# A change to a kernel

A Trainium2 kernel in raw Bass. Each change is traced through the code before it is run; then its result is given, and at the end why.

## The inputs

From the reference program:

~~~python
kernel_name = 'mk_vit_tower_cls_d1_tok_img256_r4_f965d7'
~~~

The reference program's inputs, by name, type and shape:

~~~text
x: float32 [32, 64, 64, 3]
cls_tok: float32 [1, 1, 64]
L0_tok_fc0_w: float32 [3, 32]
L0_tok_fc0_b: float32 [32]
L0_tok_sw0: float32 [32, 32, 20, 20]
L0_tok_cw0: float32 [32, 32]
L0_tok_cb0: float32 [32]
L0_tok_sw1: float32 [32, 32, 20, 20]
L0_tok_cw1: float32 [32, 32]
L0_tok_cb1: float32 [32]
L0_tok_sw2: float32 [32, 32, 20, 20]
L0_tok_cw2: float32 [32, 32]
L0_tok_cb2: float32 [32]
L0_tok_sw3: float32 [32, 32, 20, 20]
L0_tok_cw3: float32 [32, 32]
L0_tok_cb3: float32 [32]
L0_tok_fc1_w: float32 [32, 64]
L0_tok_fc1_b: float32 [64]
L0_tok_fc2_w: float32 [64, 1]
L0_tok_fc2_b: float32 [1]
L0_attn_w_qkv: float32 [64, 192]
L0_attn_b_qkv: float32 [192]
L0_attn_w_proj: float32 [64, 64]
L0_attn_b_proj: float32 [64]
L0_ffn_gate_w: float32 [64, 64]
L0_ffn_lattice_weights: float32 [64, 64, 64]
L0_ffn_out_w: float32 [64, 64]
L0_ffn_out_b: float32 [64]
L0_ffn_ln_g: float32 [64]
L0_ffn_ln_b: float32 [64]
~~~

## The kernel

This version passes the check below. Parts that the changes do not touch are left out, as marked.

~~~python
from contextlib import ExitStack
import concourse.bass as bass
from concourse import mybir
NIMG, GRID, CH, MODES, LAYERS = 32, 64, 32, 20, 4
FC = 64
RI = 2
B4 = 4
NG = 4
GIMG = B4 * NG
PASSES = NIMG // GIMG
PIX = GRID * GRID
BANK = 512
KYG = MODES // B4
KXD = MODES // B4
MIXB = KYG * KXD
KOUT = RI * MODES
Q = 32
OCT = 8
NOCT = GIMG // OCT
ROUNDS = GIMG // 2
SPW = KYG * KOUT
N_MIX = (MIXB + 3) // 4
SETS = 2
RING = 5
SLOT = [0, 1, 2, 3, 4]
LAST = MODES - B4
FB = 4
EXPAND_AT = 4
BIAS = CH
DH0 = CH + 1
EH0 = DH0 + KOUT
TABLE = EH0 + 4 * Q
TOK = GRID + 1
HEADS, HD = 8, 8
EXPERTS, TOPK = 64, 6
RADIUS = 32
EH = EXPERTS // 2
EPS = 1e-5
NT = NIMG * TOK
BC = 4
NC = NIMG // BC
CT = BC * TOK
NZ = 5
ZT = NT // NZ
VH = HD + 1
LW = EXPERTS + 2
SENTINEL = -3.0e38
LB = 8
LK = NIMG // LB
PAIRS = EXPERTS // 2
PROJECT_AT = [(k + 2) * PAIRS + 8 + 2 * i for k in range(LK - 1) for i in range(LB // BC)]
ADD_AT = [n + 2 for n in PROJECT_AT]
CENTRE_AT = [(k + 2) * PAIRS + 14 for k in range(LK - 1)]
FINISH_AT = [(k + 2) * PAIRS + 20 for k in range(LK - 1)]
ZR = 6
LN_STEP = 13
SELECTED = EXPERTS // 16
LAG = 3
TAIL_LOADS = 13
CONST_LOADS = 8
F32, BF16 = mybir.dt.float32, mybir.dt.bfloat16
ALU = mybir.AluOpType
ACT = mybir.ActivationFunctionType
AX = mybir.AxisListType
class Count:
    def __init__(self, sem, per_turn, unit=1, credit=0):
        self.sem, self.stride, self.unit, self.credit = sem, per_turn * unit, unit, credit
class Steps:
    def __init__(self, eng):
        self.eng, self.turn = eng, 0
    def wait(self, count, done):
        value = self.turn * count.stride + done * count.unit + count.credit
        if value > 0:
            self.eng.wait_ge(count.sem, value)
    def next(self):
        self.turn += 1
def vit_kernel(nc, coords_w, coords_c, expand0, fc0_t, tables, spec_w, fc1_w, fc1_b, fc2_w, fc2_b,
# ... lines 78 to 81 left out
    with ctx:
        def sb(name, shape, dt=F32):
            return ctx.enter_context(nc.sbuf_tensor(name, shape, dt))
        def sem(name):
            return ctx.enter_context(nc.semaphore(name))
        X = sb("X", [128, NG, B4, 4, 4, GRID])
        XC = sb("XC", [128, GIMG, 2, GRID])
        WORK = sb("WORK", [128, 2 * 5120])
        SPEC = sb("SPEC", [128, KYG, MODES, RI * GIMG])
        SW = sb("SW", [128, RING, B4, MODES * CH])
        MIXED = sb("MIXED", [128, MIXB * 128])
# ... lines 93 to 95 left out
        XP = work[:, 0:4096].rearrange("p (s h u c v) -> p s h u c v", s=4, h=2, c=CH, v=2)
        Z = [work[:, at:at + 1024].rearrange("p (y c v) -> p y c v", c=CH, v=2) for at in (8192, 9216, 6144, 7168)]
        COORDS = work[:, 8192:10240].rearrange("p (s h u c v) -> p s h u c v", s=NOCT, h=2, c=CH, v=2)
        ZC = work[:, 0:2048].rearrange("p (s y c v) -> p s y c v", s=NOCT, c=CH, v=2)
        G = work[:, 0:8192].rearrange("p (s b h o v) -> p s b h o v", s=2, b=B4, o=CH, v=2)
        MODE = [m.rearrange("p (y k o) -> p y k o", y=2, o=2 * CH)
                for m in (work[:, 8192:8192 + 2 * MODES * CH], spec_mem[:, 0:2 * MODES * CH])]
        FH = work[:, 4096:8192].rearrange("p (r n) -> p r n", n=BANK)
        HO = work[:, 8192:10240].rearrange("p (a b) -> p a b", a=4)
        DW = sb("DW", [128, 2, 2 * Q])
        EW = sb("EW", [128, 3 * GRID])
        ident = sb("ident", [128, 128])
        TABLES = sb("TABLES", [128, LAYERS, TABLE])
# ... lines 109 to 115 left out
        WQKVZ, WP = sb("WQKV", [128, 3 * GRID]), sb("WP", [GRID, GRID])
        WQKV = WQKVZ[0:GRID]
        BQK, BV, BP = sb("BQK", [GRID, 2]), sb("BV", [TOK, GRID]), sb("BP", [TOK, GRID])
        GATE, WO, OB = sb("GATE", [GRID, EXPERTS]), sb("WO", [128, GRID]), sb("OB", [TOK, GRID])
        LNG, LNB = sb("LNG", [TOK, GRID]), sb("LNB", [TOK, GRID])
        HM = sb("HM", [GRID, HEADS])
        OUTSIDE = sb("OUTSIDE", [TOK, TOK])
        BAND4 = sb("BAND4", [TOK, 4 * TOK])
        T1 = work[:, 0:5120].rearrange("p (s a b) -> p s a b", s=2, a=KOUT)
        TR = work[:, 5120:10240].rearrange("p (r a b c) -> p r a b c", r=2, a=B4, b=MODES)
        PSALL = ctx.enter_context(nc.psum_tensor("PSALL", [128, 8, BANK], F32))
        PS = [PSALL[:, i, :] for i in range(8)]
# ... lines 128 to 130 left out
        NF = GIMG * FB // 2
# ... lines 132 to 134 left out
        mix_full, mix_ready = Count(sem("mix_full"), N_MIX), Count(sem("mix_ready"), N_MIX)
        piece_used = Count(sem("weights_piece_used"), KYG, credit=KYG - 1)
# ... lines 137 to 148 left out
        ho_out = Count(sem("hidden_stored"), NG, unit=128)
        arena = X[:].rearrange("p g b q c w -> p (g b q c w)")
        H = arena[0:TOK, 0:2048].rearrange("p (b d) -> p b d", b=NIMG)
        Y = arena[0:TOK, 2048:6144].rearrange("p (b t d) -> p b t d", b=NIMG, t=2)
        TMP = arena[0:TOK, 6144:8192].rearrange("p (b d) -> p b d", b=NIMG)
        YT = arena[:, 8192:8192 + NT]
        QTW = arena[:, 10272:10272 + NT + 128]
        QT = QTW[0:GRID, 0:NT]
        KT = arena[0:GRID, 12352:12352 + NT]
        V = T1[0:TOK, 0].rearrange("p a b -> p (a b)")[:, 0:NIMG * HEADS * VH].rearrange("p (b h e) -> p b h e", b=NIMG, h=HEADS)
        VZ = T1[:, 0].rearrange("p a b -> p (a b)")
        O = T1[0:TOK, 1].rearrange("p a b -> p (a b)")[:, 0:2048].rearrange("p (b d) -> p b d", b=NIMG)
        modes_mem = TR.rearrange("p r a b c -> p (r a b c)")
        KMZ = modes_mem[:, 0:2 * HEADS * CT].rearrange("p (r h t) -> p r h t", r=2, h=HEADS)
        KM = KMZ[0:GRID]
        sw_mem = SW[:].rearrange("p a b c -> p (a b c)")
        HT = HEADS * TOK
        PR = sw_mem[0:TOK, 0:4 * HT].rearrange("p (r h t) -> p r h t", r=4, h=HEADS)
        PTZ = sw_mem[:, 4 * HT:6 * HT].rearrange("p (r h t) -> p r h t", r=2, h=HEADS)
        PT = PTZ[0:TOK]
        NV = TMP
        OT = MIXED[0:GRID, 0:2 * CT].rearrange("p (r t) -> p r t", r=2)
        LG = arena[0:TOK, 12352:12352 + NIMG * LW].rearrange("p (b e) -> p b e", b=NIMG)
        LR = MIXED[0:TOK, 0:NIMG * LW].rearrange("p (b e) -> p b e", b=NIMG)
        SC = arena[0:TOK, 10272:10272 + NIMG * EXPERTS].rearrange("p (b e) -> p b e", b=NIMG)
        SC3 = work[0:TOK, 0:NIMG * 6 * EH].rearrange("p (b g t e) -> p g b t e", b=NIMG, g=2, t=3)
        ZX = modes_mem[:, NT:NT + ZR * ZT].rearrange("p (r t) -> p r t", r=ZR)
        LT = modes_mem[:, 0:NT]
        PARTS3 = [sw_mem[:, g * NT // 2:(g + 1) * NT // 2].bitcast(BF16) for g in range(2)]
        REST = [sw_mem[:, at:at + NT] for at in (6 * HT + 1024, 6 * HT + 1024 + NT)]
        WE = spec_mem[:, 0:EXPERTS // 2 * GRID].rearrange("p (e d) -> p e d", d=GRID)
        SEL = sw_mem[:, 6 * HT:6 * HT + 1024].bitcast(BF16).rearrange("p (e n) -> p e n", n=128)
        SQ = T1[0:TOK].rearrange("p s a b -> p (s a b)")[:, 0:NIMG * GRID].rearrange("p (b d) -> p b d", b=NIMG)
        M8 = spec_mem[0:TOK, 2560:2560 + NIMG * 8].rearrange("p (b e) -> p b e", b=NIMG)
        smx = sb("smx", [TOK, NIMG, HEADS])
        emx = sb("emx", [TOK, NIMG, HEADS])
        rden = sb("rden", [TOK, NIMG, HEADS])
        st = sb("st", [TOK, 4, NIMG])
        h_in, last_h_in, tail_w = sem("tokens_loaded"), sem("last_tokens_loaded"), sem("tail_weights_loaded")
        middle_h_in, wide_zeroed, keys_clear = sem("middle_tokens_loaded"), sem("qkv_rows_zeroed"), sem("keys_place_clear")
        hidden_tokens = hid_scr.rearrange("p g b (h w) -> h (p g b) w", w=GRID)
        keys_zeroed, probs_zeroed = sem("lower_keys_zeroed"), sem("lower_probabilities_zeroed")
        we_in, sel_ready, zeros_set = sem("expert_weights_loaded"), sem("selector_ready"), sem("part_zeros_set")
        nv_full, nv_ready, em_ready, nw_ready = sem("outside_full"), sem("outside_ready"), sem("exp_max_ready"), sem("outside_weighed")
        ones_set = sem("ones_set")
        high_ready, rest_ready, mid_ready, lo_ready = sem("high_ready"), sem("rest_ready"), sem("middle_ready"), sem("low_ready")
        dve_step = sem("dve_step")
        var_ready, dev_ready = sem("variance_ready"), sem("deviation_ready")
        centred, squared, y_ready = sem("centred"), sem("squared"), sem("layernorm_ready")
        hb_ready, hl_ready, ob_ready = sem("residual_and_bias_ready"), sem("residual_and_shift_ready"), sem("output_bias_ready")
        sum_ready, mean_ready, square_sum_ready = sem("sums_ready"), sem("means_ready"), sem("square_sums_ready")
        inverse_ready, half_ready = sem("inverse_deviations_ready"), sem("first_half_normalized")
# ... lines 201 to 218 left out
        SPR = [PSALL[:, 2 * i:2 * i + 2, 0:4 * TOK] for i in range(2)]
        PTP = PSALL[:, 4:6, 0:4 * TOK]
        def straight(eng, i):
            at = 64 * (i // 2) + RI * LAST
            eng.dma_start(MODE[0][at:at + RI * B4, i % 2].rearrange("p k o -> p (k o)"),
                          MIXED[NG * i:128:GIMG, LAST // B4 * MODES * CH:]).then_inc(straight_in.sem, 16)
        def tail_sync(sp):
            sp.dma_start(H[1:TOK, NIMG - B4:], hidden_tokens[:, NIMG - B4:]).then_inc(last_h_in, 16)
            sp.dma_start(WE, w_expert).then_inc(we_in, 16)
            for k in range(LK):
                a = slice(k * LB, (k + 1) * LB)
                if k < LK - 1:
                    sp.wait_ge(out_ready, k + 1)
                else:
                    sp.wait_ge(last_ready, 1)
                sp.dma_start(out.rearrange("b t d -> t b d")[:, a], TMP[:, a]).then_inc(out_stored, 16)
            sp.wait_ge(out_stored, 16 * LK)
        def tail_tensor(pe):
            pe.wait_ge(tail_w, 16 * TAIL_LOADS)
            pe.wait_ge(wide_zeroed, 1)
            def transposes(c, src, width, dst, full):
                for i in range(BC):
                    m = pe.transpose(dst[0:width, i * TOK:(i + 1) * TOK], src(c * BC + i), ident[0:TOK, 0:TOK])
                m.then_inc(full, 1)
            def qkv(c):
                pe.wait_ge(yt_ready, c + 1)
                x = YT[:, c * CT:(c + 1) * CT]
                if c:
                    pe.wait_ge(q_ready, c)
                pe.matmul(PS[2][:, 0:CT], WQKVZ[:, 0:2 * GRID], x, start=True, stop=True).then_inc(q_full, 1)
                if c:
                    pe.wait_ge(k_ready, c)
                pe.matmul(PS[3][:, 0:CT], WQKVZ[:, GRID:3 * GRID], x, start=True, stop=True).then_inc(k_full, 1)
                if c:
                    pe.wait_ge(v_ready, c)
                for i in range(BC):
                    b = c * BC + i
                    m = pe.matmul(PS[4][0:TOK, i * GRID:(i + 1) * GRID], YT[0:GRID, b * TOK:(b + 1) * TOK],
                                  WQKV[:, 2 * GRID:3 * GRID], start=True, stop=True)
                m.then_inc(v_full, 1)
            def outside_sums(c):
                pe.wait_ge(v_ready, c + 1)
                if c >= 2:
                    pe.wait_ge(nv_ready, c - 1)
                pe.matmul(PS[5 + c % 2][0:TOK, 0:BC * GRID].rearrange("p (b h e) -> p b h e", b=BC, h=HEADS), OUTSIDE[:],
                          V[:, c * BC:(c + 1) * BC, :, 0:HD], start=True, stop=True).then_inc(nv_full, 1)
            for c in range(NC + 2):
                if c < NC:
                    pe.wait_ge(y_ready, c * BC // LB + 1)
                    if c >= 2:
                        pe.wait_ge(yt_ready, c - 1)
                    transposes(c, lambda b: Y[:, b, 0, :], GRID, PS[c % 2], yt_full)
                if 1 <= c <= NC:
                    qkv(c - 1)
                if c >= 2:
                    outside_sums(c - 2)
            def scores(b):
                if b == 0:
                    pe.wait_ge(q_ready, NC)
                    pe.wait_ge(k_ready, NC)
                    pe.wait_ge(v_ready, NC)
                    pe.wait_ge(yt_ready, NC)
                    pe.wait_ge(nv_ready, NC)
                    pe.wait_ge(ones_set, 1)
                if b % BC == 0:
                    pe.wait_ge(km_ready, HEADS * (b // BC + 1))
                if b == 0:
                    pe.wait_ge(keys_zeroed, 1)
                    pe.wait_ge(probs_zeroed, 1)
                    for i in range(4):
                        pe.matmul(SPR[0][:, 0, :], ident[:], KMZ[:, 0, 0:4, 0:TOK], start=True, stop=True)
                if b >= 2:
                    pe.wait_ge(s_ready, b - 1)
                for hf in range(2):
                    m = pe.matmul(SPR[b % 2][:, hf, :], QTW[:, b * TOK:b * TOK + 128],
                                  KMZ[:, b // BC % 2, 4 * hf:4 * hf + 4, b % BC * TOK:(b % BC + 1) * TOK],
                                  start=True, stop=True)
                m.then_inc(s_full, 1)
            def turn_probs(b):
                pe.wait_ge(exp_ready, b + 1)
                if b:
                    pe.wait_ge(pt_ready, b)
                for h in range(HEADS):
                    m = pe.transpose(PTP[0:TOK, h // 4, h % 4 * TOK:(h % 4 + 1) * TOK], PR[:, b % 4, h, :],
                                     ident[0:TOK, 0:TOK])
                m.then_inc(pt_full, 1)
            def values(b):
                pe.wait_ge(pt_ready, b + 1)
                if b % BC == 0 and b:
                    pe.wait_ge(o_ready, b // BC)
                for h in range(HEADS):
                    at, v = (b % BC * HEADS + h) * VH, (b * HEADS + h) * VH
                    m = pe.matmul(PS[6][0:TOK, at:at + HEADS * VH], PTZ[:, b % 2, h, :], VZ[:, v:v + HEADS * VH],
                                  start=True, stop=True)
                m.then_inc(o_full, 1)
            def turn_attended(c):
                pe.wait_ge(o_ready, c + 1)
                if c:
                    pe.wait_ge(pj_ready, c)
                transposes(c, lambda b: O[:, b, :], GRID, PS[7], ot_full)
            def project(c):
                pe.wait_ge(ot_ready, c + 1)
                for i in range(BC):
                    m = pe.matmul(PS[7][0:TOK, i * GRID:(i + 1) * GRID], OT[:, c % 2, i * TOK:(i + 1) * TOK], WP[:],
                                  start=True, stop=True)
                m.then_inc(pj_full, 1)
# ... lines 325 to 361 left out
            def broadcast(n):
                z, ep = n // PAIRS, n % PAIRS
                if ep == 0:
                    pe.wait_ge(lo_ready, 2 * -(-(z + 1) * ZT // CT))
                if n >= 4:
                    pe.wait_ge(zx_ready, n - 3)
                pe.matmul(PS[n % 4][:, 0:ZT], SEL[:, ep % (EH // 2), :], PARTS3[2 * ep // EH][:, z * ZT:(z + 1) * ZT],
                          start=True, stop=True).then_inc(bc_full, 1)
            def expert_products(n):
                z, ep = n // PAIRS, n % PAIRS
                pe.wait_ge(zx_ready, n + 2)
                if ep == 0 and z >= 2:
                    pe.wait_ge(lt_ready, z - 1)
                for i in range(2):
                    m = pe.matmul(PS[4 + z % 2][64 * i:64 * i + GRID, 0:ZT], WE[:, ep + i, :], ZX[:, (n + i) % ZR, :],
                                  start=(ep == 0), stop=(ep == PAIRS - 2), tile_position=(0, 64 * i), skip_group_check=True)
                m.then_inc(zx_used, 1)
            def output_projection(c):
                pe.wait_ge(lt_ready, -(-(c + 1) * CT // ZT))
                if c == 0:
                    pe.wait_ge(rest_ready, 2 * NC)
                if c >= 2:
                    pe.wait_ge(f_ready, c - 1)
                for i in range(BC):
                    b = c * BC + i
                    m = pe.matmul(PS[6 + c % 2][0:TOK, i * GRID:(i + 1) * GRID], LT[:, b * TOK:(b + 1) * TOK], WO[:],
                                  start=True, stop=True)
                m.then_inc(f_full, 1)
# ... lines 390 to 399 left out
        def tail_scalar(act):
            act.wait_ge(tail_w, 16 * TAIL_LOADS)
            def feature_rows(c, rows, done):
                act.wait_ge(yt_full, done + c + 1)
                nc.scalar.copy(YT[0:rows, c * CT:(c + 1) * CT], PS[c % 2][0:rows, 0:CT]).then_inc(yt_ready, 1)
            def deviation(n, k):
                a = slice(k * LB, (k + 1) * LB)
                act.wait_ge(var_ready, n * LK + k + 1)
                nc.scalar.activation(st[:, 2, a], st[:, 1, a], ACT.Sqrt).then_inc(dev_ready, 1)
            def mask_keys(c, heads):
                for h in heads:
                    nc.scalar.activation(KM[:, c % 2, h, :], KT[:, c * CT:(c + 1) * CT], ACT.Copy,
                                         scale=HM[:, h:h + 1]).then_inc(km_ready, 1)
            for k in range(LK - 1):
                deviation(0, k)
            feature_rows(0, GRID, 0)
            for c in range(NC):
                if c == 3:
                    deviation(0, LK - 1)
                    act.wait_ge(keys_clear, 1)
                    act.wait_ge(k_ready, 1)
                if c >= 4:
                    mask_keys(0, range(2 * (c - 4), 2 * (c - 3)))
                if c + 1 < NC:
                    feature_rows(c + 1, GRID, 0)
                act.wait_ge(q_full, c + 1)
                nc.scalar.activation(QT[:, c * CT:(c + 1) * CT], PS[2][0:GRID, 0:CT], ACT.Identity, bias=BQK[:, 0:1]
                                     ).then_inc(q_ready, 1)
                act.wait_ge(k_full, c + 1)
                nc.scalar.activation(KT[:, c * CT:(c + 1) * CT], PS[3][0:GRID, 0:CT], ACT.Identity, bias=BQK[:, 1:2]
                                     ).then_inc(k_ready, 1)
                if c:
# ... lines 432 to 457 left out
            def exp_logits(k):
                a = slice(k * LB, (k + 1) * LB)
                act.wait_ge(le_ready, k + 1)
                nc.scalar.activation(SC[:, a], SC[:, a], ACT.Exp).then_inc(lx_ready, 1)
# ... lines 462 to 472 left out
            def high_part(c):
                for g in range(2):
                    act.wait_ge(st_full, 2 * c + g + 1)
                    nc.scalar.copy(PARTS3[g][0:3 * EH, c * CT:(c + 1) * CT], PS[6 + g][0:3 * EH, 0:CT]).then_inc(high_ready, 1)
            def middle_part(c):
                for g in range(2):
                    act.wait_ge(rest_ready, 2 * c + g + 1)
                    for r in (EH, 2 * EH):
                        m = nc.scalar.copy(PARTS3[g][r:r + EH, c * CT:(c + 1) * CT], REST[g][r:r + EH, c * CT:(c + 1) * CT])
                    m.then_inc(mid_ready, 1)
# ... lines 483 to 495 left out
        def outside_sums_out(act, c):
            act.wait_ge(nv_full, c + 1)
            nc.scalar.copy(NV[:, c * BC:(c + 1) * BC, :], PS[5 + c % 2][0:TOK, 0:BC * GRID].rearrange("p (b d) -> p b d", b=BC)
                           ).then_inc(nv_ready, 1)
        def turn_out(act, c):
            act.wait_ge(ot_full, c + 1)
            nc.scalar.copy(OT[:, c % 2, :], PS[7][0:GRID, 0:CT]).then_inc(ot_ready, 1)
        def tail_pool(pool):
            pool.wait_ge(tail_w, 16 * TAIL_LOADS)
            def square(n, k):
                a = slice(k * LB, (k + 1) * LB)
                pool.wait_ge(centred, n * LK + k + 1)
                nc.gpsimd.tensor_tensor(Y[:, a, 1, :] if n < 2 else SQ[:, a], TMP[:, a], TMP[:, a], ALU.mult).then_inc(squared, 1)
            for k in range(LK - 1):
                square(0, k)
            pool.wait_ge(squared, LK - 1)
            pool.wait_ge(ho_out.sem, PASSES * ho_out.stride)
            pool.sem_inc(keys_clear, 1)
            nc.gpsimd.memset(KMZ[GRID:128], 0.0).then_inc(keys_zeroed, 1)
            pool.wait_ge(keys_zeroed, 1)
            nc.gpsimd.memset(PTZ[GRID:128], 0.0).then_inc(probs_zeroed, 1)
            pool.wait_ge(probs_zeroed, 1)
            square(0, LK - 1)
            def residual_and_bias(k):
                a = slice(k * LB, (k + 1) * LB)
                nc.gpsimd.tensor_tensor(H[:, a], H[:, a], BP[:].unsqueeze(1).broadcast_to([TOK, LB, GRID]), ALU.add).then_inc(hb_ready, 1)
            def weigh_outside(c):
                a = slice(c * BC, (c + 1) * BC)
                pool.wait_ge(em_ready, c + 1)
                nc.gpsimd.tensor_tensor(NV[:, a].rearrange("p b (h e) -> p (b h) e", h=HEADS),
                                        NV[:, a].rearrange("p b (h e) -> p (b h) e", h=HEADS),
                                        emx[:, a].rearrange("p b h -> p (b h)").unsqueeze(2).broadcast_to([TOK, BC * HEADS, HD]),
                                        ALU.mult).then_inc(nw_ready, 1)
            pool.wait_ge(nv_ready, NC)
            for i in range(LN_STEP + LK * LB):
                if i < NIMG:
                    pool.wait_ge(max_ready, i + 1)
                    nc.gpsimd.tensor_tensor(PR[:, i % 4], PR[:, i % 4],
                                            smx[:, i, :].unsqueeze(2).broadcast_to([TOK, HEADS, TOK]),
                                            ALU.subtract).then_inc(sub_ready, 1)
                if i < 3 * SELECTED:
                    r, e = EH * (i // SELECTED), i % SELECTED * 8
                    pool.wait_ge(sub_ready, i + 1)
                    nc.gpsimd.tensor_copy(SEL[r:r + EH].rearrange("p a n -> p (a n)").rearrange("p (e n) -> p e n", e=EH)[:, e:e + 8],
                                          ident[r:r + EH, r + e:r + e + 8].unsqueeze(2).broadcast_to([EH, 8, GRID])
                                          ).then_inc(sel_ready, 1)
                    pool.wait_ge(sel_ready, i + 1)
                if i == 3 * SELECTED:
                    pool.wait_ge(sub_ready, i + 1)
                    nc.gpsimd.memset(SEL[3 * EH:128], 0.0).then_inc(sel_ready, 1)
                    pool.wait_ge(sel_ready, i + 1)
                if i < NIMG and i % LB == 5:
                    residual_and_bias(i // LB)
# ... lines 549 to 552 left out
            for k in range(LK):
                a = slice(k * LB, (k + 1) * LB)
                pool.wait_ge(chosen, k + 1)
                pool.wait_ge(lx_ready, k + 1)
                nc.gpsimd.tensor_tensor(SC[:, a], SC[:, a], TMP[:, a], ALU.mult).then_inc(weighed, 1)
            pool.wait_ge(weighed, LK)
            for g in range(2):
                nc.gpsimd.memset(PARTS3[g][3 * EH:128], 0.0).then_inc(zeros_set, 1)
                pool.wait_ge(zeros_set, g + 1)
            for c in range(NC):
                t = slice(c * CT, (c + 1) * CT)
                for g in range(2):
                    pool.wait_ge(mid_ready, 2 * c + g + 1)
                    low = PARTS3[g][2 * EH:3 * EH, t]
                    nc.gpsimd.tensor_tensor(low, REST[g][2 * EH:3 * EH, t], low, ALU.subtract).then_inc(lo_ready, 1)
            pool.wait_ge(lo_ready, 2 * NC)
            whole = [TOK, NIMG, GRID]
            nc.gpsimd.tensor_tensor(H, H, LNB[:].unsqueeze(1).broadcast_to(whole), ALU.add).then_inc(hl_ready, 1)
            nc.gpsimd.tensor_tensor(SC, Y[:, :, 0, :], OB[:].unsqueeze(1).broadcast_to(whole), ALU.add).then_inc(ob_ready, 1)
            pool.wait_ge(hl_ready, 1)
            for k in range(LK):
                square(2, k)
                if k < LK - 1:
                    a = slice(k * LB, (k + 1) * LB)
                    pool.wait_ge(ln_ready, k + 1)
                    nc.gpsimd.tensor_tensor(TMP[:, a], TMP[:, a], LNG[:].unsqueeze(1).broadcast_to([TOK, LB, GRID]), ALU.mult
                                            ).then_inc(scaled, 1)
                    pool.wait_ge(scaled, k + 1)
                    nc.gpsimd.tensor_tensor(TMP[:, a], TMP[:, a], H[:, a], ALU.add).then_inc(out_ready, 1)
        def tail_vector(dve):
            steps = [0]
            def link(ins):
                steps[0] += 1
                ins.then_inc(dve_step, 1)
                dve.wait_ge(dve_step, steps[0])
            def over(x, n=LB):
                return x.unsqueeze(2).broadcast_to([TOK, n, GRID])
            def rows(x, n):
                return x.unsqueeze(1).broadcast_to([TOK, n, GRID])
            def centre(src, k):
                a = slice(k * LB, (k + 1) * LB)
                link(nc.vector.reduce_sum(st[:, 0, a], src[:, a], AX.X))
                link(nc.vector.tensor_scalar(st[:, 0, a], st[:, 0, a], 1.0 / GRID, None, ALU.mult))
                nc.vector.tensor_tensor(TMP[:, a], src[:, a], over(st[:, 0, a]), ALU.subtract).then_inc(centred, 1)
            def variances(squares, n, k):
                a = slice(k * LB, (k + 1) * LB)
                dve.wait_ge(squared, n * LK + k + 1)
                link(nc.vector.reduce_sum(st[:, 1, a], squares[:, a], AX.X))
                nc.vector.tensor_scalar(st[:, 1, a], st[:, 1, a], 1.0 / GRID, EPS, ALU.mult, ALU.add).then_inc(var_ready, 1)
            def deviations(n, k):
                a = slice(k * LB, (k + 1) * LB)
                dve.wait_ge(dev_ready, n * LK + k + 1)
                link(nc.vector.reciprocal(st[:, 3, a], st[:, 2, a]))
                return a
            def first_norm(k):
                a = deviations(0, k)
                nc.vector.tensor_tensor(Y[:, a, 0, :], TMP[:, a], over(st[:, 3, a]), ALU.mult).then_inc(y_ready, 1)
            def in_head(m):
                if m in (9, 10):
                    if m == 9:
                        dve.wait_ge(fc1_full.sem, fc1_full.stride + GIMG)
                        dve.wait_ge(h_in, 32)
                    centre(H, m - 9)
                if m in (11, 12):
                    variances(Y[:, :, 1, :], 0, m - 11)
                if m == 15:
                    dve.wait_ge(middle_h_in, 16)
                    centre(H, 2)
            def tail():
# ... lines 622 to 638 left out
                def attended(c):
                    a = slice(c * BC, (c + 1) * BC)
                    heads = lambda x: x.rearrange("p b (h e) -> p (b h) e", h=HEADS)
                    sums = PS[6][0:TOK, 0:BC * HEADS * VH].rearrange("p (n e) -> p n e", e=VH)
                    inverse = rden[:, a, :].rearrange("p b h -> p (b h)")
                    dve.wait_ge(o_full, (c + 1) * BC)
                    nc.vector.reciprocal(inverse.unsqueeze(2), sums[:, :, HD:VH])
                    dve.wait_ge(nw_ready, c + 1)
                    link(nc.vector.tensor_tensor(heads(O[:, a, :]), sums[:, :, 0:HD], heads(NV[:, a, :]), ALU.subtract))
                    nc.vector.tensor_tensor(heads(O[:, a, :]), heads(O[:, a, :]),
                                            inverse.unsqueeze(2).broadcast_to([TOK, BC * HEADS, HD]), ALU.mult).then_inc(o_ready, 1)
                def residual(c):
                    a = slice(c * BC, (c + 1) * BC)
                    dve.wait_ge(pj_full, c + 1)
                    dve.wait_ge(hb_ready, c * BC // LB + 1)
                    nc.vector.tensor_tensor(H[:, a, :], PS[7][0:TOK, 0:BC * GRID].rearrange("p (b d) -> p b d", b=BC),
                                            H[:, a, :], ALU.add).then_inc(pj_ready, 1)
                for i in range(LN_STEP + LK * LB + 3):
# ... lines 657 to 669 left out
                    if i >= LN_STEP:
# ... lines 671 to 681 left out
                        if k < LK and step == 5:
                            dve.wait_ge(squared, LK + k + 1)
                            nc.vector.reduce_sum(st[:, 1, a], Y[:, a, 1, :], AX.X).then_inc(square_sum_ready, 1)
                        if k < LK and step == 6:
# ... lines 686 to 711 left out
                def expert_scores(k):
                    a = slice(k * LB, (k + 1) * LB)
                    dve.wait_ge(weighed, k + 1)
                    link(nc.vector.reduce_sum(st[:, 0, a], SC[:, a], AX.X))
                    link(nc.vector.reciprocal(st[:, 3, a], st[:, 0, a]))
                    for g in range(2):
                        thrice = [TOK, LB, 3, EH]
                        nc.vector.tensor_tensor(SC3[:, g, a], SC[:, a, g * EH:(g + 1) * EH].unsqueeze(2).broadcast_to(thrice),
                                                st[:, 3, a].unsqueeze(2).unsqueeze(3).broadcast_to(thrice), ALU.mult).then_inc(sc_ready, 1)
                def rest(k):
                    for c in range(k * LB // BC, (k + 1) * LB // BC):
                        t = slice(c * CT, (c + 1) * CT)
                        for g in range(2):
                            dve.wait_ge(high_ready, 2 * c + g + 1)
                            nc.vector.tensor_tensor(REST[g][0:3 * EH, t], PS[6 + g][0:3 * EH, 0:CT], PARTS3[g][0:3 * EH, t], ALU.subtract
                                                    ).then_inc(rest_ready, 1)
# ... lines 728 to 734 left out
                F = SC
                def add_projection(c):
                    a = slice(c * BC, (c + 1) * BC)
                    if c == 0:
                        dve.wait_ge(ob_ready, 1)
                    dve.wait_ge(f_full, c + 1)
                    nc.vector.tensor_tensor(F[:, a, :], PS[6 + c % 2][0:TOK, 0:BC * GRID].rearrange("p (b d) -> p b d", b=BC),
                                            F[:, a, :], ALU.add).then_inc(f_ready, 1)
                def centre_last(k):
                    dve.wait_ge(f_ready, (k + 1) * LB // BC)
                    centre(F, k)
                def finish_last(k):
                    variances(SQ, 2, k)
                    a = deviations(2, k)
                    nc.vector.tensor_tensor(TMP[:, a], TMP[:, a], over(st[:, 3, a]), ALU.mult).then_inc(ln_ready, 1)
# ... lines 750 to 773 left out
        def _(sp):
            def load_coords(p):
                sp.dma_start(COORDS.rearrange("p s h u c v -> p (s h u c v)"), coords_w[p]).then_inc(xw_in.sem, 16)
                sp.dma_start(XC[:].rearrange("p b c w -> p (b c w)"), coords_c[p]).then_inc(xc_in.sem, 16)
# ... lines 778 to 785 left out
            def load_piece(kxd, layer):
                slot = SLOT[kxd]
                if slot in SLOT[:kxd]:
                    turn.wait(piece_used, SLOT.index(slot) + 1)
                else:
                    turn.wait(piece_used, -SLOT[::-1].index(slot))
                for j in range(B4):
                    r = 64 * (j // 2) + j % 2
                    sp.dma_start(pieces[slot][r:64 * (j // 2) + 64:2, j, :],
                                 spec_w[layer, kxd, j]
                                 ).then_inc(piece_in[slot].sem, 16)
            def load_modes(n, rows, count):
                for x in range(2):
                    sp.dma_start(MODE[n % 2][64 * x:64 * x + rows].rearrange("p y k o -> p y (k o)"),
                                 spec_scr[n].rearrange("x (s i) m -> (x s) i m", i=B4)[0:rows, 2 * x:2 * x + 2]).then_inc(count.sem, 16)
# ... lines 801 to 819 left out
            def load_pieces(l):
                for kxd in range(RING):
                    load_piece(kxd, l)
# ... lines 823 to 850 left out
        def _(pe):
# ... lines 852 to 857 left out
            def dft_columns(banks, pixels):
                for i in range(2):
                    for h in range(2):
                        for j in range(2):
                            for p in range(4):
                                m = pe.matmul(banks[p][64 * j:64 * j + 64, 256 * i:256 * i + 256], DW[Q * p:Q * p + Q, h, :],
                                              pixels[Q * p:Q * p + Q, i, h, 4 * j:4 * j + 4].rearrange("p u c v -> p c u v"),
                                              start=(h == 0), stop=(h == 1), skip_group_check=True, tile_position=(Q * p, 64 * j))
                return m
            def columns(r):
                cols.wait(xp_ready, 2 * r + 2)
                if r == 1:
                    turn.wait(x_ready, 0)
                elif r:
                    cols.wait(z_ready, 2 * r)
                s = 2 * r % 4
                dft_columns(w_bank if r else PS[4:8], XP[:, s:s + 2]).then_inc(c_full.sem, 1)
            def dft_rows(l, bank, at, z):
                for kyg in range(KYG):
                    m = pe.matmul(bank[:, at + kyg * KOUT:at + kyg * KOUT + 128],
                                  z[:, 2 * kyg:2 * kyg + 2].rearrange("p y c v -> p (y c v)"), TABLES[:, l, DH0:DH0 + 128],
                                  start=True, stop=True)
                return m
            def rows(l, k):
                r = k // 2
                cols.wait(z_ready, max(k + 1, 2))
                if k % 2 == 0:
                    if r < 2:
                        turn.wait(g_ready, 0)
                    else:
                        turn.wait(sp_ready, r - 1)
                m = dft_rows(l, spec_bank[r % 2], k % 2 * SPW, Z[k % 4])
                if k % 2:
                    m.then_inc(sp_full.sem, 1)
            def forward(l):
                for r in range(ROUNDS):
                    rows(l, 2 * r)
                    if r + 1 < ROUNDS:
                        columns(r + 1)
                    rows(l, 2 * r + 1)
            def first_columns_dft():
                firsts.wait(xw_in, 1)
                dft_columns(PS[4:8], COORDS).then_inc(c0_full.sem, 1)
            def first_pointwise():
                for i in range(OCT):
                    for p in range(4):
                        m = pe.matmul(PS[3][Q * p:Q * p + Q, i * CH:(i + 1) * CH], F0[:, i, :], TABLES[0:CH, 0, 0:CH],
                                      start=True, stop=True, tile_position=(0, Q * p))
                m.then_inc(w0_full.sem, 1)
            def first_rows(s):
                firsts.wait(z0_ready, s + 1)
                m = dft_rows(0, PS[2], s * SPW, ZC[:, s])
                if s == NOCT - 1:
                    m.then_inc(s0_full.sem, 1)
            def first_expand(r):
                if r == 0:
                    firsts.wait(s0_ready, 1)
                    firsts.wait(w0_ready, 1)
                if r >= 2:
                    turn.wait(sp_ready, r - 1)
                for i in range(2 * r, 2 * r + 2):
                    m = pe.matmul(PS[2 + r % 2][:, i % 2 * SPW:(i % 2 + 1) * SPW], E0[:, i % OCT, :],
                                  S0[:, i // OCT * SPW:(i // OCT + 1) * SPW], start=True, stop=True)
                m.then_inc(sp_full.sem, 1)
                if r == ROUNDS - 1:
                    firsts.next()
            def mix():
                for blk in range(MIXB):
# ... lines 926 to 937 left out
                    if kyg == KYG - 1:
                        m.then_inc(piece_used.sem, 1)
                    if blk % 4 == 3 or blk == MIXB - 1:
                        if kyg == KYG - 1:
                            m = pe.matmul(mix_bank[job % 2][32 * q:32 * q + RI * GIMG, (blk % 4) * 128:(blk % 4 + 1) * 128],
                                          SPEC[:, kyg, 4 * kxd + q, :], pieces[SLOT[kxd]][:, :, c:c + CH],
                                          start=True, stop=True, tile_position=(0, 32 * q))
                        m.then_inc(mix_full.sem, 1)
            def inverse_rows(l, n, y):
                if n == 0 and y == 0:
# ... lines 948 to 962 left out
            def pointwise(l, n, t):
                for half in range(2):
                    if n or t:
                        turn.wait(x_ready, 2 * (2 * n + t) - 1 + half)
                    elif l == 0:
                        passes.wait(xc_in, 1)
                    for z in range(2):
                        p, bank = 2 * z + half, PS[2 * half + z]
# ... lines 971 to 981 left out
            def image_columns(n, t, p, b):
                for c in range(2):
                    h = 4 * (2 * p + t)
                    for z in range(2):
                        m = pe.matmul(PS[2 * p + z][:, 2 * b * GRID:(2 * b + 2) * GRID],
                                      G[64 * z:64 * z + 64, n % 2, b, h:h + 4, :, c].rearrange("p q o -> p (q o)"),
                                      EW[64 * z:64 * z + 64, (1 - c) * GRID:(3 - c) * GRID],
                                      start=False, stop=True, skip_group_check=True, tile_position=(64 * z, 0))
                return m
            def first_columns(l):
                for y in range(2):
                    for x in range(2):
                        turn.wait(g_ready, 2 * y + x + 1)
                        for p in range(2):
                            m = image_columns(0, 0, p, 2 * x + y)
                            if y and x:
                                m.then_inc(x_full.sem, 1)
                        if y == 0 and x == 0:
                            inverse_rows(l, 0, 1)
            def inverse_columns(n, t):
                for p in range(2):
                    for y in range(2):
                        for x in range(2):
                            if t == 0 and p == 0:
                                turn.wait(g_ready, 4 * n + 2 * y + x + 1)
                            m = image_columns(n, t, p, 2 * x + y)
                    m.then_inc(x_full.sem, 1)
            def keep_busy(count):
                for i in range(count):
                    pe.matmul(spec_bank[0][:, :], ident[:], work[:, 0:BANK], start=True, stop=True)
# ... lines 1012 to 1039 left out
            for p in range(PASSES):
# ... lines 1041 to 1047 left out
                for m0 in range(GIMG + 1):
                    if m0 < GIMG:
                        for d in range(4):
# ... lines 1051 to 1053 left out
                            if d % 2 == 0 and k >= 2:
                                passes.wait(fc1_ready, k - 1)
                            for j in range(2):
                                m = pe.matmul(PS[4 + d][FC * j:FC * (j + 1), :], W1[Q * d:Q * d + Q, :],
# ... lines 1058 to 1061 left out
                    if m0:
                        if m0 >= 3:
                            passes.wait(fc2_ready, m0 - 2)
                        passes.wait(fc1_ready, 2 * m0)
                        for i in range(FB):
                            m = pe.matmul(PS[(m0 - 1) % 2][32 * i:32 * i + 32, :], W2[:], FH[:, (m0 - 1) % 2 * FB + i, :],
                                          start=True, stop=True, tile_position=(0, 32 * i))
                        m.then_inc(fc2_full.sem, 1)
                    if p + 1 < PASSES:
# ... lines 1071 to 1074 left out
                        if EXPAND_AT <= m0 < EXPAND_AT + ROUNDS:
                            first_expand(m0 - EXPAND_AT)
                passes.wait(fc2_ready, GIMG)
                passes.next()
            tail_tensor(pe)
        @block.scalar
        def _(act):
            act.sem_inc(x_ready.sem, x_ready.credit)
            turn, passes, firsts = Steps(act), Steps(act), Steps(act)
            def spectrum(r, banks):
                turn.wait(sp_full, r + 1)
                nc.scalar.copy(
                    SPEC[:].rearrange("p k x (r i n) -> p n i (k x) r", r=RI, n=NG)[:, r // 2, 2 * (r % 2):2 * (r % 2) + 2],
                    banks[r % 2][:, 0:2 * SPW].rearrange("p (b n r) -> p b n r", b=2, r=RI)
                ).then_inc(sp_ready.sem, 1)
            def mixed(p, l):
                for j in range(N_MIX):
                    turn.wait(mix_full, j + 1)
                    w = min(BANK, MIXB * 128 - j * BANK)
                    nc.scalar.copy(MIXED[:, j * BANK:j * BANK + w].rearrange("p (n o v) -> p n v o", o=CH, v=2),
                                   mix_bank[j % 2][:, 0:w].rearrange("p (n v o) -> p n v o", o=CH, v=2)).then_inc(mix_ready.sem, 1)
                turn.wait(mix_ready, N_MIX)
                if l == 0 and p:
                    act.wait_ge(ho_out.sem, p * ho_out.stride)
                for i in range(2, B4):
                    straight(act, i)
            def activated(l, n, t, p):
                turn.wait(x_full, 4 * n + 2 * t + p + 1)
                nc.scalar.activation(
                    X[:, n].rearrange("p b (z d) c w -> p d z b (c w)", z=2)[:, p, :, :, 2 * t * GRID:2 * (t + 1) * GRID],
                    PSALL[:, 2 * p:2 * p + 2, :].rearrange("p z (b n) -> p z b n", b=B4),
                    ACT.Gelu, bias=TABLES[:, l, BIAS:BIAS + 1]).then_inc(x_ready.sem, 1)
            def first_spectrum():
                firsts.wait(s0_full, 1)
                nc.scalar.copy(S0[:], PS[2][:, 0:NOCT * SPW]).then_inc(s0_ready.sem, 1)
                firsts.next()
            def layer(p, l):
                if l:
                    for r in range(ROUNDS):
                        spectrum(r, spec_bank)
                mixed(p, l)
                for n in range(NG):
                    for t in range(SETS):
                        for d in range(2):
                            activated(l, n, t, d)
# ... lines 1120 to 1122 left out
            for p in range(PASSES):
# ... lines 1124 to 1126 left out
                for m in range(GIMG):
                    for e in range(2):
                        k = 2 * m + e
                        passes.wait(fc1_full, k + 1)
                        if m >= 2 and e == 0:
                            passes.wait(fc2_full, m - 1)
                        s = k % 4 * 2
                        nc.scalar.activation(FH[:, s:s + 2, :], PSALL[:, 4 + 2 * e:6 + 2 * e, :], ACT.Gelu, bias=B1[:, 0:1]
# ... lines 1135 to 1143 left out
        def _(dve):
# ... lines 1145 to 1150 left out
            def pixels_onto_partitions(k):
                n, b = k // B4, k % B4
                if k == 0:
                    turn.wait(x_full, 12 - 4 * NG)
                turn.wait(x_ready, 4 * (n + 1) - 4 * NG)
                if k >= 4:
                    cols.wait(c_full, (k - 4) // 2 + 1)
                nc.vector.transpose(XP[:, k % 4].rearrange("p h u c v -> p (h u) v c"),
                                    X[:, n, b].rearrange("p q c (h w) -> p h (q c) w", h=2)).then_inc(xp_ready.sem, 1)
            def rows_onto_partitions(z, bank, b):
                return nc.vector.transpose(
                    z.rearrange("p y c v -> p c y v"),
                    PSALL[:, bank:bank + 4, 256 * b:256 * b + 256].rearrange("p k (c g) -> p c k g", c=CH))
            def first_rows_onto_partitions():
                firsts.wait(c0_full, 1)
                for s in range(NOCT):
                    rows_onto_partitions(ZC[:, s], 4, s).then_inc(z0_ready.sem, 1)
            def first_weights():
                firsts.wait(w0_full, 1)
                nc.vector.tensor_copy(W0[:].rearrange("p a b -> p (a b)"), PS[3][:, 0:OCT * CH]).then_inc(w0_ready.sem, 1)
                firsts.next()
            def inverse_rows_out(n, y, x):
                if x == 0:
                    turn.wait(ih_full, 2 * n + y + 1)
                    if n >= 2 and y == 0:
                        turn.wait(x_full, 4 * (n - 1))
                nc.vector.transpose(G[:, n % 2, 2 * x + y].rearrange("p h o v -> p o h v"),
                                    PSALL[:, 4 + 2 * x:6 + 2 * x, :].rearrange("p k (h o v) -> p (k h) o v", o=CH, v=2)
                                    .rearrange("p h o v -> p o h v")
                                    ).then_inc(g_ready.sem, 1)
# ... lines 1181 to 1200 left out
            for p in range(PASSES):
# ... lines 1202 to 1207 left out
                if p + 1 < PASSES:
                    first_rows_onto_partitions()
                for m in range(GIMG):
                    if m % 4 == 0 and m:
                        passes.wait(ho_out, m // 4)
                    if m == 1 and p + 1 < PASSES:
                        first_weights()
                    if p == PASSES - 1:
                        in_head(m)
                    passes.wait(fc2_full, m + 1)
                    nc.vector.tensor_scalar(HO[:, m % 4, :], PS[m % 2], B2[:, 0:1], None, ALU.add
                                            ).then_inc(fc2_ready.sem, 1)
                passes.wait(ho_out, NG)
                passes.next()
            tail()
        @block.gpsimd
        def _(pool):
            nc.gpsimd.memset(WQKVZ[GRID:128], 0.0).then_inc(wide_zeroed, 1)
            pool.wait_ge(wide_zeroed, 1)
            nc.gpsimd.memset(SW[:], 0.0).then_inc(ring_zeroed, 1)
            pool.wait_ge(ring_zeroed, 1)
            for dst, src in [(WQKVZ[0:GRID], w_qkv), (BQK, b_qk), (BV, b_v), (WP, w_proj), (BP, b_proj), (GATE, gate_w),
                             (WO, out_w), (OB, out_b), (LNG, ln_g), (LNB, ln_b), (HM, head_mask),
                             (OUTSIDE, outside), (BAND4, band4)]:
                pool.dma_start(dst[:], src).then_inc(tail_w, 16)
            tail_pool(pool)
def row_of(layer, p, q, c):
    return 16 * p + 4 * q + c if layer % 2 else 4 * p + 16 * q + c
def constants():
# ... lines 1237 to 1265 left out
    return {
        "dft_w": dft_w.reshape(128, 2, 2 * Q).astype(f), "rows": rows,
        "head_mask": np.kron(np.eye(HEADS, dtype=f), np.ones((HD, 1), f)),
        "outside": 1 - band, "band4": np.tile(band * f(HD ** -0.5), (1, 4)),
        "idft_w": np.pad(idft_w.reshape(128, GRID), ((0, 0), (GRID, GRID))).astype(f), "ident": np.eye(128, dtype=f),
    }
def layout(inputs):
# ... lines 1273 to 1294 left out
    for l in range(LAYERS):
        table[:, l, 0:CH], table[:, l, BIAS] = np.tile(tok[f"cw{l}"].T, (4, 1)), np.tile(tok[f"cb{l}"], 4)
# ... lines 1297 to 1301 left out
    d["fc1_w"] = np.tile(tok["fc1_w"], (B4, 1))
    d["fc1_b"] = np.tile(tok["fc1_b"], 2)[:, None]
# ... lines 1304 to 1311 left out
    every = lambda v: np.tile(v, (TOK, 1))
    d["b_v"], d["b_proj"] = every(att["b_qkv"][2 * GRID:]), every(att["b_proj"])
    d["gate_w"], d["out_w"] = ffn["gate_w"].T, np.tile(ffn["out_w"].T, (2, 1))
    d["w_expert"] = ffn["lattice_weights"].reshape(EXPERTS // 2, 128, GRID).transpose(1, 0, 2)
    d["out_b"], d["ln_g"], d["ln_b"] = every(ffn["out_b"]), every(ffn["ln_g"]), every(ffn["ln_b"])
    d["cls_rows"] = np.tile(a["cls_tok"].reshape(1, 1, GRID), (1, NIMG, 1))
    return {k: np.ascontiguousarray(v) for k, v in d.items()}
INS = ["coords_w", "coords_c", "expand0", "fc0_t", "tables", "spec_w", "fc1_w", "fc1_b", "fc2_w", "fc2_b",
       "w_qkv", "b_qk", "b_v", "w_proj", "b_proj", "gate_w", "w_expert", "out_w", "out_b", "ln_g", "ln_b", "cls_rows",
       "head_mask", "outside", "band4", "dft_w", "idft_w", "ident"]
def program(nc, arrays):
    args = [nc.dram_tensor(f"in_{n}", arrays[n].shape, F32, kind="ExternalInput").ap() for n in INS]
    args.append(nc.dram_tensor("spec_scr", (NG, KXD, B4 * RI * B4, MODES * CH), F32).ap())
    args.append(nc.dram_tensor("hid_scr", (PASSES, NG, B4, PIX), F32).ap())
    args.append(nc.dram_tensor("out", (NIMG, TOK, GRID), F32, kind="ExternalOutput").ap())
    vit_kernel(nc, *args)
def kernel(**inputs):
    import concourse.bacc as bacc
    from concourse.bass_utils import run_bass_kernel_spmd
    nc = bacc.Bacc("TRN2", target_bir_lowering=False, num_devices=1)
    arrays = layout(inputs)
    program(nc, arrays)
    r = run_bass_kernel_spmd(nc, [{f"in_{n}": arrays[n] for n in INS}], core_ids=[0])
    return r.results[0]["out"]
~~~

## The check

Each version is built for the chip and then run in the instruction-level simulator with its race detector on. The run must end, and the outputs must be finite and agree with the reference within bounds. A version can fail by a data race, a semaphore race, a deadlock, NaN or inf, wrong values, a read of memory that it has not written, or a refusal by the build. The simulator fills memory that was never written with NaN and refuses most reads of bytes that still belong to an earlier tile.

## Change 1, to the kernel above

~~~diff
--- before.py
+++ after.py
@@ -159,9 +159,9 @@
         VZ = T1[:, 0].rearrange("p a b -> p (a b)")
         O = T1[0:TOK, 1].rearrange("p a b -> p (a b)")[:, 0:2048].rearrange("p (b d) -> p b d", b=NIMG)
         modes_mem = TR.rearrange("p r a b c -> p (r a b c)")
-        KMZ = modes_mem[:, 0:2 * HEADS * CT].rearrange("p (r h t) -> p r h t", r=2, h=HEADS)
+        sw_mem = SW[:].rearrange("p a b c -> p (a b c)")
+        KMZ = sw_mem[:, 8320:8320 + 2 * HEADS * CT].rearrange("p (r h t) -> p r h t", r=2, h=HEADS)
         KM = KMZ[0:GRID]
-        sw_mem = SW[:].rearrange("p a b c -> p (a b c)")
         HT = HEADS * TOK
         PR = sw_mem[0:TOK, 0:4 * HT].rearrange("p (r h t) -> p r h t", r=4, h=HEADS)
         PTZ = sw_mem[:, 4 * HT:6 * HT].rearrange("p (r h t) -> p r h t", r=2, h=HEADS)
@@ -185,7 +185,7 @@
         rden = sb("rden", [TOK, NIMG, HEADS])
         st = sb("st", [TOK, 4, NIMG])
         h_in, last_h_in, tail_w = sem("tokens_loaded"), sem("last_tokens_loaded"), sem("tail_weights_loaded")
-        middle_h_in, wide_zeroed, keys_clear = sem("middle_tokens_loaded"), sem("qkv_rows_zeroed"), sem("keys_place_clear")
+        middle_h_in, wide_zeroed = sem("middle_tokens_loaded"), sem("qkv_rows_zeroed")
         hidden_tokens = hid_scr.rearrange("p g b (h w) -> h (p g b) w", w=GRID)
         keys_zeroed, probs_zeroed = sem("lower_keys_zeroed"), sem("lower_probabilities_zeroed")
         we_in, sel_ready, zeros_set = sem("expert_weights_loaded"), sem("selector_ready"), sem("part_zeros_set")
@@ -262,6 +262,8 @@
                     pe.wait_ge(nv_ready, c - 1)
                 pe.matmul(PS[5 + c % 2][0:TOK, 0:BC * GRID].rearrange("p (b h e) -> p b h e", b=BC, h=HEADS), OUTSIDE[:],
                           V[:, c * BC:(c + 1) * BC, :, 0:HD], start=True, stop=True).then_inc(nv_full, 1)
+            for i in range(6):
+                pe.matmul(PS[7], ident[:], TABLES[:, :, 0:128], start=True, stop=True)
             for c in range(NC + 2):
                 if c < NC:
                     pe.wait_ge(y_ready, c * BC // LB + 1)
@@ -285,8 +287,6 @@
                 if b == 0:
                     pe.wait_ge(keys_zeroed, 1)
                     pe.wait_ge(probs_zeroed, 1)
-                    for i in range(4):
-                        pe.matmul(SPR[0][:, 0, :], ident[:], KMZ[:, 0, 0:4, 0:TOK], start=True, stop=True)
                 if b >= 2:
                     pe.wait_ge(s_ready, b - 1)
                 for hf in range(2):
@@ -416,7 +416,6 @@
             for c in range(NC):
                 if c == 3:
                     deviation(0, LK - 1)
-                    act.wait_ge(keys_clear, 1)
                     act.wait_ge(k_ready, 1)
                 if c >= 4:
                     mask_keys(0, range(2 * (c - 4), 2 * (c - 3)))
@@ -506,16 +505,13 @@
                 a = slice(k * LB, (k + 1) * LB)
                 pool.wait_ge(centred, n * LK + k + 1)
                 nc.gpsimd.tensor_tensor(Y[:, a, 1, :] if n < 2 else SQ[:, a], TMP[:, a], TMP[:, a], ALU.mult).then_inc(squared, 1)
-            for k in range(LK - 1):
-                square(0, k)
-            pool.wait_ge(squared, LK - 1)
-            pool.wait_ge(ho_out.sem, PASSES * ho_out.stride)
-            pool.sem_inc(keys_clear, 1)
+            pool.wait_ge(piece_used.sem, piece_used.credit + PASSES * LAYERS * piece_used.stride)
             nc.gpsimd.memset(KMZ[GRID:128], 0.0).then_inc(keys_zeroed, 1)
             pool.wait_ge(keys_zeroed, 1)
             nc.gpsimd.memset(PTZ[GRID:128], 0.0).then_inc(probs_zeroed, 1)
             pool.wait_ge(probs_zeroed, 1)
-            square(0, LK - 1)
+            for k in range(LK):
+                square(0, k)
             def residual_and_bias(k):
                 a = slice(k * LB, (k + 1) * LB)
                 nc.gpsimd.tensor_tensor(H[:, a], H[:, a], BP[:].unsqueeze(1).broadcast_to([TOK, LB, GRID]), ALU.add).then_inc(hb_ready, 1)
@@ -1217,7 +1213,8 @@
                     passes.wait(fc2_full, m + 1)
                     nc.vector.tensor_scalar(HO[:, m % 4, :], PS[m % 2], B2[:, 0:1], None, ALU.add
                                             ).then_inc(fc2_ready.sem, 1)
-                passes.wait(ho_out, NG)
+                if p + 1 < PASSES:
+                    passes.wait(ho_out, NG)
                 passes.next()
             tail()
         @block.gpsimd
~~~

### Trace

1. The diff, hunk by hunk.
 - `KMZ` moves from `modes_mem` (`work` from column 5120) to `sw_mem[:, 8320:...]`, that is `SW`. `sw_mem` is now defined earlier.
 - Semaphore `keys_clear` is no longer created.
 - Six matmuls into `PS[7]`, with `ident` stationary and `TABLES[:, :, 0:128]` moving, are added before the qkv loop.
 - Four warm-up matmuls on `SPR[0]` in `scores(0)` are removed.
 - ACT's `act.wait_ge(keys_clear, 1)` goes; `k_ready >= 1` stays.
 - Pool: the squares move behind the two memsets. `ho_out` and `keys_clear` give way to a wait on `piece_used` at credit + PASSES*LAYERS*stride.
 - DVE: `passes.wait(ho_out, NG)` is skipped in the last pass.

2. Bounds. `SW` holds 5*4*640 = 12800 floats per partition. CT = 260, so `KMZ` takes 2*8*260 = 4160 and spans 8320..12480. HT = 520: `PR` 0..2080, `PTZ` 2080..3120, `SEL` 3120..4144. NT = 2080, so `REST` spans 4144..6224 and 6224..8304. `PARTS3` spans 0..2080. `KMZ` clears `REST` by 16 floats, so no tail tensor in `SW` overlaps it. One ring slot is 2560 floats: slot 3 is 7680..10240 and slot 4 is 10240..12800. `KMZ` therefore lies on the weights of slots 3 and 4.

3. Names. `keys_clear` had one increment and one wait, and both are gone. `sw_mem` is defined before `PR` uses it. In the printed lines nothing dangles.

4. Added PE matmuls. The moving operand is [128, 4, 128] = 512 columns and the output is one 2 KiB bank of fp32, which is legal. TABLE = 33 + 40 + 128 = 201, so 0:128 lies inside each row. Could ACT still read bank 7 for the head? `passes.wait(fc1_ready, 2 * m0)` reaches m0 = 16, so all 32 activations are done, and `fc2_ready` follows. The next printed use of `PS[7]` is the PE's own transposes. `TABLES` is filled in left-out lines; columns 0:33 are tiled over all partitions in the host code. The matmuls also stand after `tail_w`.

5. Removed warm-up. It wrote a scratch result into `SPR[0][:, 0]`, which `scores(0)` overwrites with `start=True`. The `keys_zeroed` and `probs_zeroed` waits stay in place.

6. DVE without the last `ho_out` wait. `HO` is `work` 8192..10240, and store DMAs may still be reading it. Which tail writes reach it? `V` is 0..2304, `O` 2560..4608, `SC3` 0..6144, `LT` 5120..7200, `ZX` 7200..9696. Only `ZX` reaches `HO`, in the expert stage. That stage needs every token, including `H[1:TOK, NIMG - B4:]`, loaded from `hid_scr`. Those loads can be right only after the stores completed; SP's own wait for that is left out. The old `KMZ` at 5120..9280 did need a `ho_out` wait, which was Pool's own, and it has moved away. This closes as far as the printed lines go.

7. Pool order of squares. DVE's `centre(H, 0..2)` does not wait for Pool. `variances` waits for `squared`, which now follows the memsets. The memsets depend only on `piece_used` and on Pool itself, so no cycle forms.

8. The value waited for. Stride = KYG = 5 and credit = 4, so the wait is 4 + 2*4*5 = 44. `load_piece(4)` in turn 0 waits for 0 + 0 + 4 = 4, so the credit has to be given before any use. The mix adds 5 per layer at `kyg == KYG-1`, hence 40 over eight layers. The total is exactly 44, met by the last increment alone. There is no deadlock and no ambiguity.

9. What does the 44th increment cover? MIXB = 25, so the last block is blk = 24 with kyg = 4 and kxd = 4, whichever index is outer. The code runs `m.then_inc(piece_used.sem, 1)`. Then `blk == MIXB - 1` holds and `kyg == KYG - 1` holds, so another matmul is issued with moving operand `pieces[SLOT[kxd]][:, :, c:c + CH]`. Only that one carries `mix_full`. It reads slot 4 on all 128 partitions after the increment Pool waits for.

10. Do the bytes meet? Slot 4 starts at 10240, with blocks of 640 per j. For any c in 0..608, j = 1 reads from 10880 + c, at most up to 11520. That is inside `KMZ`, 8320..12480. `nc.gpsimd.memset(KMZ[GRID:128], 0.0)` writes partitions 64..127 there, and the repeated matmul reads those partitions. The definition of `pieces` is left out, but `load_piece` indexes it as [partition, j, columns], which fits `SW[:, slot]`.

11. Does any other wait order the memset after that read? Pool's printed program before it is memset `WQKVZ`, memset `SW`, the weight DMAs, the `tail_w` wait, then `piece_used >= 44`. `tail_w` counts input loads only. In the earlier text the squares waited for `centred`, and `ho_out` came from the end of the head, long after `mix_full`. Both now stand behind the memset or are gone. The Trainium skill's TensorE page says matmuls complete in program order: the repeated one completes after the signalled one, and an increment fires on completion of its own instruction. So the semaphore says nothing about the repeat. Pool may start while it streams.

12. Is the same pattern safe for SP's refill of slot 4? Its surrounding waits are in left-out lines, and `load_piece` alone would not show it. This does not decide Pool's case, whose waits are all printed.

13. ACT's writes to `KM` on partitions 0..63. ACT has waited for `mix_full` to the end, then for `q_full` and `yt_full`, so these are behind the repeat. The `PTZ` memset touches 2080..3120 in slots 0 and 1. The repeat of block 24 reads slot 4 only, and earlier matmuls complete before the signalled one. Both are ordered.

14. Weighing. The bounds, the semaphore total, the new matmuls and the dropped `ho_out` wait hold. The fault is the Pool memset against the repeated last mix matmul of layer 3, pass 1. It is unordered on every schedule, though the window is only one short matmul. A detector that follows ordering should report it; values would most likely stay right. A data race is the forecast, with some doubt because the lines of `mix` are partly unseen and the window is narrow.

Verdict before the run: it fails with a data race (chance of passing: 24 in 100).

### Result

The version failed with a data race.

~~~text
RaceCondition: Single-core race (core 0)
WRITE(SW) without proper synchronization with prior op READ(SW) which is PE instruction #6361, but this WRITE is only synchronized with PE instructions through #6360.
Prior Instruction I-7661 :  PE Matmult out=[dt.float32@PSALL_set+396288:[[4096, 32], [1, 128]]] in=[dt.float32@SW_set+10848:[[12800, 128], [640, 4], [1, 32]], dt.float32@SPEC_set+3168:[[3200, 128], [1, 32]]] start_tensor_calc=True stop_tensor_calc=True tile_size=(128, 32) tile_position=(0, 96)  update:S[mix_full]++1
Current Instruction I-13108 :  PL Memset wait:S[weights_piece_used]>=44 out=[dt.float32@SW_set+827520:[[12800, 64], [1, 4160]]] mode=Const constant=0  update:S[lower_keys_zeroed]++1
~~~

## Trying a fix

Step 9 found it. PE #6361 (I-7661, SW from 10848, `update:S[mix_full]++1`) is the repeat; Pool's I-13108, at 827520 = 64 * 12800 + 8320, waits for `weights_piece_used` >= 44, covering PE only through #6360. Pool needs `mix_full`'s last increment, carried by the repeat itself.

~~~diff
--- before.py
+++ after.py
@@ -506,5 +506,5 @@
                 pool.wait_ge(centred, n * LK + k + 1)
                 nc.gpsimd.tensor_tensor(Y[:, a, 1, :] if n < 2 else SQ[:, a], TMP[:, a], TMP[:, a], ALU.mult).then_inc(squared, 1)
-            pool.wait_ge(piece_used.sem, piece_used.credit + PASSES * LAYERS * piece_used.stride)
+            pool.wait_ge(mix_full.sem, mix_full.credit + PASSES * LAYERS * mix_full.stride)
             nc.gpsimd.memset(KMZ[GRID:128], 0.0).then_inc(keys_zeroed, 1)
             pool.wait_ge(keys_zeroed, 1)
~~~

With `MIXB` = 25, each mix gives `mix_full` seven increments, so eight layers give 56, the value now waited for. The last one belongs to the repeat, and earlier matmuls complete before it, so both memsets are ordered behind every mix read. Nothing waits in a cycle. The remaining risk is a second fault behind the dropped `ho_out` wait, whose cover by SP's token load likely rests on left-out lines. Chance of passing: 87 in 100.

The patched version passed the check.

The run confirms that Pool's wait for `mix_full` at 56 orders both memsets behind the repeat and that the dropped `ho_out` waits pass this check; the patched version was not run on a chip. The patch cures the fault, keeps every part of the change but Pool's wait on `piece_used`, and gives up only a start before the repeat ends. `load_piece` also waits for `piece_used`; whether left-out lines order its refill is not shown. The forecast's `ho_out` remark guessed at such lines.

## Why change 1 failed

The rule: the skill's PSUM page says that an engine-attached update fires on that instruction's completion, so an increment covers nothing issued later. A buffer's next writer on another engine, as Pool is here, must be ordered after the completion of its last reader, by that reader's own increment or by one that can come only after it.

Before the change, `KMZ` lay in `modes_mem`, and Pool first waited for `centred` and the final `ho_out`, both after the mixing.

On a chip, a zero read by the repeat would spoil the last mix output, but whether its operand is already streamed when 44 arrives is not settled by any page; not run.

The trace in hindsight. The forecast was right. Steps 9 to 11 decided it, and they hold. The message's read starts at c = 608, the end of the range that step 10 allowed. Step 10 bounds only the j = 1 run; j = 0 and j = 2 overlap as well. Steps 4, 6, 8 and 12 leaned on left-out lines: the filling of `TABLES`, SP's token-load wait, the giving of the credit, and the refill of slot 4. The patched version keeps the new matmuls, the dropped `ho_out` wait and the refill code, so under this check those doubts close for the simulator only. It no longer waits for 44; that this value is reached is shown by the failing run, whose message has the memset running behind that wait.

To carry over. When a buffer is reused behind a "piece used" semaphore, check that the instruction carrying the increment is the last reader of those bytes or completes after it, especially where a conditional repeat of the same read follows it.
